# A change to a kernel

A Trainium2 kernel in raw Bass. Each change is traced through the code before it is run; then its result is given, and at the end why.

## The inputs

From the reference program:

~~~python
kernel_name = 'mk_prb_d2_jaxref_r8_f5b2c4'
~~~

The reference program's inputs, by name, type and shape:

~~~text
L0_attn_x: float32 [16, 256, 128]
L0_attn_Wq: float32 [128, 128]
L0_attn_Wk: float32 [128, 128]
L0_attn_Wv: float32 [128, 128]
L0_attn_Wo: float32 [128, 128]
L0_ffn_Wg: float32 [128, 8]
L0_ffn_bg: float32 [8]
L0_ffn_W1: float32 [8, 128, 512]
L0_ffn_b1: float32 [8, 512]
L0_ffn_W2: float32 [8, 512, 128]
L0_ffn_b2: float32 [8, 128]
L1_attn_w_qkv: float32 [128, 384]
L1_attn_w_proj: float32 [128, 128]
L1_attn_b_proj: float32 [128]
L1_ffn_W_r: float32 [128, 128]
L1_ffn_W_k: float32 [128, 128]
L1_ffn_W_v: float32 [128, 128]
L1_ffn_mu_r: float32 [128]
L1_ffn_mu_k: float32 [128]
~~~

## The kernel

This version passes the check below. Parts that the changes do not touch are left out, as marked.

~~~python
import functools
from contextlib import ExitStack
import numpy as np
import concourse.bass as bass
from concourse import mybir
P = 128
D = 128
H, DH = 16, 8
B, T = 16, 256
TOK = B * T
NT = TOK // P
GT = 4
NG = NT // GT
NE, HID, TOPK = 8, 512, 2
NC = HID // P
# ... lines 16 to 26 stand in the diff
NCONST, NKEPT = _at, CONSTS["ones"][0]
def constant_table():
    c = np.zeros((P, NCONST), np.float32)
    row, col = np.arange(P)[:, None], np.arange(P)[None, :]
    def put(name, a):
        lo, hi = CONSTS[name]
        c[:, lo:hi] = a
    put("ident", row == col)
    put("tri_incl", row <= col)
    put("tri_excl", row < col)
    put("ones", 1.0)
    put("head_mask", np.concatenate([row // DH == col // DH, row // DH == np.arange(H)[None, :]], 1))
    put("iota", col + 0 * row)
    half = DH // 2
    inv = np.float32(10000.0) ** (-np.arange(half, dtype=np.float32) / np.float32(half))
    ang = (np.arange(T, dtype=np.float32)[:, None] * inv[None, :].astype(np.float32)).astype(np.float32)
    cos, sin = np.cos(ang), np.sin(ang)
    for name, a in (("cos", np.concatenate([cos, cos], 1)), ("sin", np.concatenate([sin, -sin], 1))):
# ... lines 45 to 50 stand in the diff
    put("token_by_tile", P * np.arange(NT) + row - TOK // 2)
    return c
def build(nc, x_in, Wq, Wk, Wv, Wo, Wg, bg, W1, b1, W2, b2, w_qkv, w_proj, b_proj, W_r, W_k, W_v,
# ... lines 54 to 56 left out
    ALU, ACT, AX = mybir.AluOpType, mybir.ActivationFunctionType, mybir.AxisListType
    ds = bass.ds
    st = ExitStack()
    def sbuf(name, shape, dt=f32):
        return st.enter_context(nc.sbuf_tensor(name, shape, dt))
    def sem(name):
        return st.enter_context(nc.semaphore(name))
# ... lines 64 to 66 left out
    def const(name):
        lo, hi = CONSTS[name]
        return cst[:, lo:hi]
    def passing(name):
        lo, hi = CONSTS[name]
        return cq[:, lo - NKEPT:hi - NKEPT]
# ... lines 73 to 79 stand in the diff
    NW = 2 * D + DA
    qkv = sbuf("qkv", [P, NT * NW])
    qkv3 = qkv[:, :].rearrange("p (n c) -> p n c", c=NW)
# ... lines 83 to 85 left out
    b1T = sbuf("b1T", [P, NE * NC])
    w2_sb = sbuf("w2_sb", [P, NE * NC, D])
    wT = sbuf("wT", [P, 4, P])
    w_in = sbuf("w_in", [P, NQ])
    wqkv2 = sbuf("wqkv2", [P, 3 * D])
    wproj = sbuf("wproj", [P, D])
# ... lines 92 to 101 stand in the diff
    NSP, N8 = NS + 1, TOPK * GT
    row_no2 = sbuf("row_no2", [P, P, 2], f16)
    token = sbuf("token", [P, NG, N8], f16)
# ... lines 105 to 113 left out
    sel = [sbuf(f"sel{n}", [P, NT]) for n in range(TOPK)]
# ... lines 115 to 117 left out
    e8 = sbuf("e8", [P, 3, NE])
    e8i = sbuf("e8i", [P, 2, NE], i32)
    opened = sbuf("opened", [P, NG, NE])
# ... lines 121 to 136 left out
    HED = H * E9 * DH
    outer = [sbuf(f"outer{n}", [P, HED])[:, :] for n in range(2)]
    high = [sbuf(f"high{n}", [P, HED], f32r)[:, :] for n in range(3)]
# ... lines 140 to 144 left out
    ones_r = sbuf("ones_r", [P, P], f32r)
    cq = sbuf("cq", [P, HED])[:, :]
    cq4 = cq.rearrange("p (h e d) -> p h e d", e=E9, d=DH)
    phi_all = sbuf("phi", [P, 2 * 2 * 2 * D])
    phib = [phi_all[:, p * 4 * D:(p + 1) * 4 * D].rearrange("p (t c) -> p t c", t=2) for p in range(2)]
    def routing(b, lo, n):
        return b[:, lo * NT * NE:(lo + n) * NT * NE]
    chosen = phi_all[:, 0:TOPK * (NT + 1) * NE // 2].bitcast(bf16).rearrange("p (k a e) -> p k a e", k=TOPK, e=NE)
    oh = chosen[:, :, 1:, :]
    lg, eqs = (routing(outer[1], n, 1).rearrange("p (a e) -> p a e", e=NE) for n in (2, 3))
    masked, behind = (routing(cq, n, 1).rearrange("p (a e) -> p a e", e=NE) for n in (0, 1))
    prod = routing(cq, 2, 2).rearrange("p (k a e) -> p k a e", k=TOPK, e=NE)
    NPRE = NE * (NT + 1)
    keep, pre, places = (w1[n][:, 0:NPRE] for n in range(3))
    places = places.rearrange("p (a e) -> p a e", e=NE)
    place_of_all = w1[3][:, 0:NT * NE].rearrange("p (a e) -> p a e", e=NE)
    hot_lo = [xn[g % NB][:, :, :].rearrange("p c f -> p (c f)").bitcast(f16)
# ... lines 162 to 171 left out
        return sum(n in BY_SCALAR for n in range(g + 1)), sum(n not in BY_SCALAR for n in range(g + 1))
    sums = sbuf("sums", [P, 2, H, E9])
    rden = sbuf("rden", [P, 2 * H])[:, :].rearrange("p (t h) -> p t h", t=2)
# ... lines 175 to 188 stand in the diff
        for name in ("ln_stats", "ln_mv", "ve_ready", "rstd_part", "shift_part", "rstd_ready", "xn_ready"))
    xT_ps, xT_ready = sem("xT_ps"), sem("xT_ready")
    xn_saved = [sem(f"xn_saved{n}") for n in range(NB)]
    qk_ps, v_ps, v_raw = sem("qk_ps"), sem("v_ps"), sem("v_raw")
    route, gate_in, gate_exp, logits_read = sem("route"), sem("gate_in"), sem("gate_exp"), sem("logits_read")
# ... lines 194 to 198 left out
    rope_ready, rot_ready, rot_last, exp_part, phi_parts, phi_ready = (
        sem("rope_ready"), sem("rot_ready"), sem("rot_last"), sem("exp_part"), sem("phi_parts"), sem("phi_ready"))
# ... lines 201 to 210 left out
    rden_ready, yT_ps, yT_ready, o_ps, x_attn = (
        sem("rden_ready"), sem("yT_ps"), sem("yT_ready"), sem("o_ps"), sem("x_attn"))
# ... lines 213 to 218 left out
    def moments(v, layer, g, n):
        for k in range(GT):
            last = nc.vector.bn_stats(stats[n][:, k, :], x_sb[:, ds(g * GT + k, 1), :])
# ... lines 222 to 226 left out
    def deviation(pool, layer, g, n):
        pool.wait_ge(ln_mv[layer], g + 1)
        nc.gpsimd.tensor_tensor(ve[n][:, :], mv[n][:, :, 1], eps4[:, :], ALU.add).then_inc(ve_ready[layer], 1)
# ... lines 230 to 235 left out
        nc.gpsimd.tensor_tensor(minus[n][:, :], mv[n][:, :, 0], rstd[n][:, :], ALU.mult).then_inc(shift_part[layer], 1)
        pool.wait_ge(shift_part[layer], n_shift)
        nc.gpsimd.tensor_tensor(shift[n][:, :], zero4[:, :], minus[n][:, :], ALU.subtract).then_inc(rstd_ready[layer], 1)
    def normalise(act, layer, g, lo=0, hi=GT):
        n = g % NB
        act.wait_ge(rstd_ready[layer], g + layer)
        if g >= NB:
            if layer == 0:
                act.wait_ge(xT_ps, g - NB + 2)
                act.wait_ge(xn_saved[n], g // NB * 16)
            else:
                act.wait_ge(xT2_ps, g - NB + 1)
        for k in range(lo, hi):
            last = nc.scalar.activation(xn[n][:, k, :], x_sb[:, g * GT + k, :], ACT.Identity,
                                        scale=rstd[g][:, k:k + 1], bias=shift[g][:, k:k + 1])
        if hi == GT:
            last.then_inc(xn_ready[layer], 1)
    def normalise_first(v):
        v.wait_ge(rstd_part[0], 1)
        for k in range(GT):
            nc.vector.tensor_scalar(xn[0][:, k, :], x_sb[:, k, :], mv[0][:, k, 0:1], rstd[0][:, k:k + 1],
                                    ALU.subtract, ALU.mult).then_inc(xn_ready[0], 1)
    def keep_warm(n, bank=2):
        for _ in range(n):
            nc.tensor.matmul(ps[bank], zeros_bf[:, :], zeros_bf[:, :].unsqueeze(1).broadcast_to([P, 4, P]),
                             start=True, stop=True)
    def xT_first(pe):
        for h in range(2):
            for t in range(2):
                pe.wait_ge(xn_ready[0], 2 * h + t + 1)
                last = nc.tensor.transpose(ps[h][:, t * P:(t + 1) * P], xn[0][:, 2 * h + t, :], ident)
            last.then_inc(xT_ps, 1)
            keep_warm(1)
    def xT_tensor(pe, g, p):
        pe.wait_ge(xn_ready[0], g + GT)
        pe.wait_ge(xT_ready, max(g, 2))
        for k in range(GT):
            last = nc.tensor.transpose(ps[p][:, k * P:(k + 1) * P], xn[g % NB][:, k, :], ident)
# ... lines 274 to 295 left out
    def xT_first_scalar(act):
        for h in range(2):
            act.wait_ge(xT_ps, h + 1)
            nc.scalar.copy(xT[0][:, 2 * h:2 * h + 2, :].rearrange("p a b -> p (a b)"), ps[h][:, 0:2 * P]
                           ).then_inc(xT_ready, 1)
    def xT_scalar(act, g, p):
# ... lines 302 to 304 left out
        nc.scalar.copy(xT[p][:, :, :].rearrange("p a b -> p (a b)"), ps[p]).then_inc(xT_ready, 1)
    def values1_scalar(act, g, h):
        act.wait_ge(v_ps, g * 2 + h + 1)
        nc.scalar.copy(qkv3[:, ds(g * GT + 2 * h, 2), 2 * D:NQ],
                       ps[6 + h][:, 0:2 * NV].rearrange("p (t c) -> p t c", t=2)).then_inc(v_raw, 1)
    def by_position(name):
        return const(name).rearrange("p (t d) -> p t d", d=DH).unsqueeze(2).broadcast_to([P, 2, 2 * H, DH])
    def rope_products(v, g, h):
        v.wait_ge(qk_ps, g * 2 + h + 1)
        raw = qk_bank(g, h).rearrange("p (t h d) -> p t h d", t=2, d=DH)
        for name, a in (("cos", qkv3), ("sin", qk_exp)):
# ... lines 316 to 332 stand in the diff
        e = qk_exp[:, ds(g * GT, GT), :].rearrange("p t (h d) -> p t h d", d=DH)
        return q[:, :, :, f * half:(f + 1) * half], e[:, :, :, (1 - f) * half:(2 - f) * half]
    def rope_sum(pool, g):
        pool.wait_ge(rope_ready, g * 2 + 2)
        for f in range(2):
            a, b = rope_terms(g, f)
            last = nc.gpsimd.tensor_tensor(a, a, b, ALU.add)
        last.then_inc(rot_ready, 1)
    BY_VECTOR = (NG - 2, NG - 1)
    def rope_sum_vector(v, g, f):
        v.wait_ge(rope_ready, g * 2 + 2)
        a, b = rope_terms(g, f)
        nc.vector.tensor_tensor(a, a, b, ALU.add).then_inc(rot_last, 1)
    def exp_relu(act, g):
# ... lines 347 to 350 left out
        nc.scalar.activation(qk_exp[:, ds(g * GT, GT), :], qkv3[:, ds(g * GT, GT), 0:2 * D], ACT.Exp).then_inc(exp_part, 1)
        if g < NG - 1:
            relu(act, g)
    def relu(act, g):
        act.wait_ge(exp_part, g + 1)
        q = qkv3[:, ds(g * GT, GT), 0:2 * D]
        nc.scalar.activation(q, q, ACT.Relu).then_inc(phi_parts, 1)
    counts = ps[1][:, 0:NPRE]
    tile_ranks = ps[0][:, 0:NT * NE].rearrange("p (a e) -> p a e", e=NE)
    def rank_tensor(pe):
        pe.wait_ge(w_late_ready, 1)
        for k in range(TOPK):
            pe.wait_ge(rank_in, k + 1)
            last = nc.tensor.matmul(counts.rearrange("p (e a) -> p a e", e=NE), ones_bf[:, :], chosen[:, k, :, :],
# ... lines 365 to 367 left out
            last = nc.tensor.matmul(tile_ranks, tri_bf[:, :], oh[:, k, :, :], start=(k == 0), stop=(k == TOPK - 1))
# ... lines 369 to 371 left out
    def turns_tensor(pe):
        pe.wait_ge(turn_key, 1)
        pe.wait_ge(v_raw, NG * 2)
        nc.tensor.matmul(ps[6][:, 0:NSP], ones_r[:, :].bitcast(f32), by_turn[:, 0, :], start=True, stop=True
# ... lines 376 to 390 left out
    def slots_till(g):
        return min((g + 1) * GT * TOPK + NE - 1, NS)
# ... lines 393 to 404 left out
    def gathers_y(pool, lo, n):
        for q in range(lo, min(lo + n, NG * N8)):
            gather_y(pool, q // N8, q % N8)
    def store(sp, base, s, at):
        j, n = slot(base, s), s % NX
        sp.wait_ge(ye_ready, j + 1)
        sp.dma_start(y_dram.rearrange("(s r) d -> s r d", r=P)[ds(at, 1), :, :].rearrange("a r d -> r (a d)"), ye[n][:, :]
# ... lines 412 to 414 left out
    def load_w1(sp, base, s, e):
        j, n = slot(base, s), s % NX
        if from_(j, NX):
            sp.wait_ge(up_ps, j - NX + 1)
        sp.dma_start(w1[n][:, :], W1[ds(e, 1), :, :].rearrange("a f h -> f (a h)")).then_inc(w1_in[n], 16)
    def xg_transpose(pe, base, s):
# ... lines 421 to 425 left out
        if batches:
            pe.wait_ge(yT_ready, batches)
        nc.tensor.transpose(ps[6][:, 0:P], xg[n][:, :], ident).then_inc(xgT_ps, 1)
# ... lines 429 to 431 left out
    def up(pe, base, s):
# ... lines 433 to 437 left out
        for c in range(NC):
            last = nc.tensor.matmul(slot_bank(j)[:, c * P:(c + 1) * P], w1[n][:, c * P:(c + 1) * P], xgT[p][:, :],
                                    start=True, stop=True)
        last.then_inc(up_ps, 1)
    def down(pe, base, s, e):
        j, p = slot(base, s), s % 2
# ... lines 444 to 455 stand in the diff
        act.wait_ge(xgT_ps, j + 1)
        if from_(j, 2):
            act.wait_ge(up_ps, j - 1)
        nc.scalar.copy(xgT[p][:, :], ps[6][:, 0:P]).then_inc(xgT_ready, 1)
    def gelu(act, base, s, e):
# ... lines 461 to 464 left out
        for c in range(NC):
            last = nc.scalar.activation(hidT[p][:, c, :], slot_bank(j)[:, c * P:(c + 1) * P], ACT.Gelu_apprx_tanh,
                                        bias=b1T[:, ds(e * NC + c, 1)])
        last.then_inc(gelu_ready, 1)
    def out_copy(act, base, s):
# ... lines 470 to 473 left out
        nc.scalar.copy(ye[n][:, :], slot_bank(j)[:, 0:D]).then_inc(ye_ready, 1)
# ... lines 475 to 505 left out
    def phi(v, b, p):
        v.wait_ge(phi_parts, b // 2 + 1)
        nc.vector.scalar_tensor_tensor(out=phib[p][:, :, :], in0=qk_exp[:, ds(b * 2, 2), :], scalar=1.0,
                                       in1=qkv3[:, ds(b * 2, 2), 0:2 * D], op0=ALU.min, op1=ALU.add).then_inc(phi_ready, 1)
    def outer_of(r):
        return outer[r].rearrange("p (h e d) -> p h e d", e=E9, d=DH)
    def attn_keys(act, b, r, p):
# ... lines 513 to 516 left out
        nc.scalar.copy(outer_of(r)[:, :, DH, :], phib[p][:, r, D:2 * D].rearrange("p (h d) -> p h d", d=DH)
                       ).then_inc(den_ready, 1)
    def attn_outer(v, b, r, p):
        k = phib[p][:, r, D:2 * D].rearrange("p (h d) -> p h d", d=DH)
        vv = qkv3[:, ds(b * 2 + r, 1), 2 * D:3 * D].rearrange("p a (e h) -> p h (a e)", h=H)
# ... lines 522 to 526 left out
        nc.vector.tensor_tensor(outer_of(r)[:, :, 0:DH, :],
                                k.unsqueeze(2).broadcast_to([P, H, DH, DH]),
                                vv.unsqueeze(3).broadcast_to([P, H, DH, DH]), ALU.mult).then_inc(outer_ready, 1)
    def attn_high(act, b, r, p):
# ... lines 531 to 535 left out
        nc.scalar.copy(high[kept(r, p)], outer[r]).then_inc(high_ready, 1)
    def attn_low(v, b, r, p):
        v.wait_ge(high_ready, b * 2 + r + 1)
        n = kept(r, p)
        nc.vector.tensor_tensor(low[n], outer[r], high[n].bitcast(f32), ALU.subtract).then_inc(low_ready, 1)
    HEADS = ((0, 5), (5, 10), (10, H))
    def attn_cumsum(pe, b, r, p):
# ... lines 543 to 546 left out
        parts = [(tri_r, kept(r, p))] + ([(ones_r, kept(0, p))] if r else [])
        for n, (lo, hi) in enumerate(HEADS):
            cols = slice(lo * E9 * DH, hi * E9 * DH)
            o = ps[n][:, 0:(hi - lo) * E9 * DH]
            for m, (w, at) in enumerate(parts):
                nc.tensor.matmul(o, w[:, :], high[at][:, cols], start=(m == 0), stop=False)
                last = nc.tensor.matmul(o, w[:, :], low[at][:, cols], start=False, stop=(m == len(parts) - 1))
        last.then_inc(cum_ps, 1)
    def attn_apply(v, b, r, p):
# ... lines 556 to 560 left out
        for n, (lo, hi) in enumerate(HEADS):
            last = nc.vector.tensor_tensor(
                cq4[:, lo:hi, :, :], ps[n][:, 0:(hi - lo) * E9 * DH].rearrange("p (h e d) -> p h e d", e=E9, d=DH),
                q[:, lo:hi, :].unsqueeze(2).broadcast_to([P, hi - lo, E9, DH]), ALU.mult)
        last.then_inc(cq_ready, 1)
    def attn_sums(v, i, r):
# ... lines 567 to 569 left out
        nc.vector.tensor_reduce(sums[:, r, :, :], cq4, AX.X, ALU.add).then_inc(sums_ready, 1)
# ... lines 571 to 573 left out
    def attn_divide(v, b):
        v.wait_ge(rden_ready, b + 1)
        if from_(b, 1):
            v.wait_ge(yT_ps, b)
# ... lines 578 to 586 stand in the diff
    def attn_yT(act, b):
# ... lines 588 to 594 stand in the diff
    def attn_tokens(act, b):
        if b == 0:
            act.wait_ge(tokens_bank, 1)
        else:
            act.wait_ge(x_attn, b)
        nc.scalar.copy(ps[5][:, 0:2 * D].rearrange("p (t c) -> p t c", t=2), x_sb[:, 2 * b:2 * b + 2, :]
                       ).then_inc(tokens_put, 1)
# ... lines 602 to 607 stand in the diff
        last.then_inc(o_ps, 1)
    def attn_x(act, b):
        act.wait_ge(o_ps, b + 1)
        nc.scalar.copy(x_sb[:, 2 * b:2 * b + 2, :], ps[5][:, 0:2 * D].rearrange("p (t c) -> p t c", t=2)
                       ).then_inc(x_attn, 1)
    Y_STEP = [SUMS_AT[2 * b + 2] + 1 for b in range(B)]
# ... lines 614 to 629 left out
    at = [0]
# ... lines 631 to 665 left out
    def x1_of(g):
        return x_sb[:, ds(g * GT, GT), :].rearrange("p a c -> p (a c)")
    def combine(v, g, lo=0, hi=GT):
        def part(n, k):
            i = g * GT + n
            return nc.vector.scalar_tensor_tensor(out=x_sb[:, i, :], in0=y_moe[:, i, k, :], scalar=sel[k][:, i:i + 1],
                                                  in1=x_sb[:, i, :], op0=ALU.mult, op1=ALU.add)
        v.wait_ge(y_in[g], 16 * N8)
        v.wait_ge(x_attn, (g * GT + hi) // 2)
        for n in range(lo, hi + 1):
            if n < hi:
                part(n, 0).then_inc(x1_part, 1)
            if n > lo:
# ... lines 679 to 683 left out
    def xT2_transpose(pe, g):
# ... lines 685 to 691 left out
        for n in range(GT):
            last = nc.tensor.transpose(ps[1][:, n * P:(n + 1) * P], xn[g % NB][:, n, :], ident)
# ... lines 694 to 696 left out
    def xT2_copy(act, g, p):
# ... lines 698 to 701 left out
        nc.scalar.copy(xT2_of(p)[:, :, 1:T + 1], ps[1].rearrange("p (b t) -> p b t", t=T)).then_inc(xT2_ready, 1)
# ... lines 703 to 729 left out
    def square_keys(v, g):
# ... lines 731 to 733 left out
        nc.vector.tensor_tensor(k_act, k_relu, k_relu, ALU.mult).then_inc(kact_ready, 1)
# ... lines 735 to 741 left out
    def divide(v, g):
# ... lines 743 to 747 left out
        nc.vector.tensor_tensor(y1.rearrange("p (n h d) -> p n h d", h=H, d=DH),
                                nd_bank[:, :, 0:D].rearrange("p n (h d) -> p n h d", d=DH),
                                rcp.unsqueeze(3).broadcast_to([P, GT, H, DH]), ALU.mult).then_inc(y1_ready, 1)
    def ffn(v, g, p):
# ... lines 752 to 755 left out
        nc.vector.scalar_tensor_tensor(out=res[p], in0=tanh_r, scalar=1.0, in1=ps[5], op0=ALU.add, op1=ALU.mult
                                       ).then_inc(ffn_ready, 1)
    def add_x1(pool, g, p):
        pool.wait_ge(ffn_ready, g + 1)
        nc.gpsimd.tensor_tensor(res[p], res[p], x1_of(g), ALU.add).then_inc(rest_ready, 1)
    def finish(v, g, p):
        v.wait_ge(rest_ready, g + 1)
        v.wait_ge(pr_ps, g + 1)
        nc.vector.tensor_tensor(res[p], ps[4], res[p], ALU.add).then_inc(res_ready, 1)
    def k_scalar(act, g):
# ... lines 766 to 771 left out
        nc.scalar.copy(v_aug[:, :, 0:D], kv_bank[:, :, D:2 * D]).then_inc(v_ready, 1)
# ... lines 773 to 778 left out
    def yT1_copy(act, g):
# ... lines 780 to 782 left out
        nc.scalar.copy(yT1, ps[1]).then_inc(yT1_ready, 1)
# ... lines 784 to 788 left out
    def gate_scalar(act, g):
# ... lines 790 to 792 left out
        nc.scalar.activation(tanh_r, ps[4], ACT.Tanh, scale=0.5).then_inc(tanh_ready, 1)
# ... lines 794 to 811 left out
    def y1_transpose(pe, g):
        pe.wait_ge(y1_ready, g + 1)
        pe.wait_ge(xT2_ready, min(g + 3, NG) if isinstance(g, int) else g + 3)
        for n in range(GT):
            last = nc.tensor.transpose(ps[1][:, n * P:(n + 1) * P], y1[:, n * P:(n + 1) * P], ident)
# ... lines 817 to 829 left out
    def keys_tensor(pe, g, p):
        if from_(g, 1):
            pe.wait_ge(ffn_ready, g)
        else:
            pe.wait_ge(x_attn, B)
        nc.tensor.matmul(ps[5], wT[:, 2, :], mix_t[p][1], start=True, stop=True).then_inc(kf_ps, 1)
# ... lines 836 to 842 stand in the diff
                                    start=False, stop=(n == GT - 1), skip_group_check=True)
        last.then_inc(pr_ps, 1)
    def KV_tensor(pe, g):
# ... lines 846 to 886 left out
    LAST, LASTP, HALF = NG - 1, (NG - 1) % 2, GT // 2
    def out_half(h):
        return ps[2 * h][:, 0:HALF * P]
    yT1_last = e_k
    def last_tensor(pe):
# ... lines 892 to 901 left out
        for h in range(2):
            pe.wait_ge(y1_half, h + 1)
            for n in range(h * HALF, (h + 1) * HALF):
                last = nc.tensor.transpose(ps[2 * h + 1][:, n * P:(n + 1) * P], y1[:, n * P:(n + 1) * P], ident)
# ... lines 906 to 912 stand in the diff
            for n in range(HALF):
                last = nc.tensor.matmul(out_half(h)[:, n * P:(n + 1) * P],
                                        yT1_last[:, (h * HALF + n) * P:(h * HALF + n + 1) * P], wproj[:, :],
                                        start=False, stop=(n == HALF - 1), skip_group_check=True)
            last.then_inc(pr_half, 1)
    def last_scalar(act):
# ... lines 919 to 925 left out
        for h in range(2):
            act.wait_ge(yT1_half_ps, h + 1)
            nc.scalar.copy(yT1_last[:, h * HALF * P:(h + 1) * HALF * P], ps[2 * h + 1][:, h * HALF * P:(h + 1) * HALF * P]
                           ).then_inc(yT1_half, 1)
    def last_vector(v):
# ... lines 931 to 939 left out
        for h in range(2):
            tiles = slice(h * HALF, (h + 1) * HALF)
            nc.vector.tensor_tensor(y1[:, h * HALF * P:(h + 1) * HALF * P].rearrange("p (n h d) -> p n h d", h=H, d=DH),
                                    nd_bank[:, tiles, 0:D].rearrange("p n (h d) -> p n h d", d=DH),
                                    rcp[:, tiles, :].unsqueeze(3).broadcast_to([P, HALF, H, DH]), ALU.mult
# ... lines 945 to 947 left out
        nc.vector.tensor_tensor(res[p], res[p], x1_of(g), ALU.add).then_inc(rest_last, 1)
        finish(v, g - 1, 1 - p)
        v.wait_ge(rest_last, 1)
        for h in range(2):
            half = res[p][:, h * HALF * P:(h + 1) * HALF * P]
            v.wait_ge(pr_half, h + 1)
            nc.vector.tensor_tensor(half, out_half(h), half, ALU.add).then_inc(res_half, 1)
# ... lines 955 to 994 left out
    def place_of(eng):
        reg = eng.alloc_register("place")
        def place(j):
            eng.reg_load(reg, slot_at[0:1, ds(j, 1)])
            return eng.snap(reg, min_val=0, max_val=NS - 1)
        return place
    def expert_of(eng):
        reg = eng.alloc_register("expert")
        def expert(j):
            eng.reg_load(reg, slot_exp[0:1, ds(j, 1)])
            return eng.snap(reg, min_val=0, max_val=NE - 1)
        return expert
    with nc.Block() as block:
        @block.sync
        def _(sp):
            def load_x(g):
                tiles = slice(g * GT, (g + 1) * GT)
                sp.dma_start(x_sb[:, tiles, :],
# ... lines 1013 to 1016 left out
            sp.wait_ge(wts_in, 16 * 4)
            for g in range(2, 5):
                load_x(g)
            sp.dma_start(cq[:, 0:NCONST - NKEPT], consts[:, NKEPT:]).then_inc(passing_in, 16)
            for g in range(5, NG):
                load_x(g)
            for n, w in enumerate((Wo, W_r, W_k, W_v)):
# ... lines 1024 to 1033 stand in the diff
                sp.dma_start(xn_dram.rearrange("(n p) d -> p n d", p=P)[:, g * GT:(g + 1) * GT, :], xn[n][:, :, :]
                             ).then_inc(xn_saved[n], 16)
            def load_w2(e):
                sp.dma_start(w2_sb[:, e * NC:(e + 1) * NC, :], W2[e, :, :].rearrange("(c p) f -> p c f", p=P)
# ... lines 1038 to 1040 left out
            sp.dma_start(wqkv2[:, :], w_qkv).then_inc(late_in, 16)
            sp.dma_start(wproj[:, :], w_proj).then_inc(late_in, 16)
            for g in range(2, NG):
                save(g)
                load_w2(g - 2)
            for e in range(NG - 2, NE):
# ... lines 1047 to 1058 stand in the diff
                sp.dma_start(rows[:, lo:lo + n], x_sb[:, :, :].rearrange("p n d -> p (n d)")[:, 0:n]).then_inc(y_filled, 16)
            sp.wait_ge(exp_ready, 1)
            expert, place = expert_of(sp), place_of(sp)
            for s in range(NX):
                load_w1(sp, 0, s, expert(s))
            sp.wait_ge(idx_ready, 2)
            sp.wait_ge(y_filled, 16 * 3)
            for j in range(NX, NS + NX + 1):
                if j < NS:
                    load_w1(sp, j - j % NX, j % NX, expert(j))
                if j > NX:
                    m = j - NX - 1
                    store(sp, m - m % NX, m % NX, place(m))
            def save_out(g, p):
                sp.wait_ge(res_ready, g + 1)
                sp.dma_start(out.rearrange("b t d -> (b t) d").rearrange("(n p) d -> p n d", p=P)[:, ds(g * GT, GT), :],
# ... lines 1075 to 1077 left out
            for h in range(2):
                sp.wait_ge(res_half, h + 1)
                lo = LAST * GT + h * HALF
                sp.dma_start(out.rearrange("b t d -> (b t) d").rearrange("(n p) d -> p n d", p=P)[:, lo:lo + HALF, :],
                             res[LASTP][:, h * HALF * P:(h + 1) * HALF * P].rearrange("p (n d) -> p n d", n=HALF)
                             ).then_inc(out_done[LASTP], 16)
            for p in range(2):
                sp.wait_ge(out_done[p], 16 * (ITS + (p == LASTP)))
        @block.scalar
        def _(act):
# ... lines 1088 to 1092 left out
            nc.scalar.copy(w_in[:, 0:2 * D], ps[4][:, 0:2 * P])
            nc.scalar.copy(w_in[:, 2 * D:3 * D].rearrange("p (e h) -> p h e", h=H),
# ... lines 1095 to 1097 left out
            for g in range(NG):
                for h in range(2):
                    values1_scalar(act, g, h)
                if g == 1:
                    act.wait_ge(passing_in, 16)
                    nc.scalar.copy(ones_bf[:, :], passing("ones"))
                    nc.scalar.copy(tri_bf[:, :], passing("tri_excl"))
                if g == 2:
                    nc.scalar.copy(tri_r[:, :], passing("tri_incl"))
                    nc.scalar.copy(ones_r[:, :], passing("ones"))
                if g == 3:
                    nc.scalar.copy(token[:, :, :].rearrange("p g n -> p (g n)"), passing("token"))
                    nc.scalar.copy(row_mat[:, :], const("row_no").broadcast_to([P, P]))
                if g == 4:
                    nc.scalar.copy(row_no2[:, :, :], passing("iota").unsqueeze(2).broadcast_to([P, P, 2])
                                   ).then_inc(small_ready, 1)
# ... lines 1114 to 1116 left out
                    normalise(act, 0, g + 2)
            exp_relu(act, 0)
            act.wait_ge(w_late_ps, 1)
# ... lines 1120 to 1125 stand in the diff
            nc.scalar.copy(slot_no2[:, :, :], ps[7][:, 0:NSP].unsqueeze(2).broadcast_to([P, NSP, 2])
                           ).then_inc(slot_no_ready, 1)
            for g in BY_SCALAR:
# ... lines 1129 to 1132 left out
                for k in range(GT):
                    at = slice(k // 2, N8 // 2, GT // 2)
                    last = nc.scalar.activation(hot_val[g % NHOT][:, at, 0:n, k % 2], hot_hi[g % NHOT][:, at, 0:n, k % 2],
                                                ACT.Copy, scale=const("token_by_tile")[:, g * GT + k:g * GT + k + 1])
                last.then_inc(val_by_scalar, 1)
            act.wait_ge(gate_in, 1)
            nc.scalar.activation(masked, behind, ACT.Exp)
            nc.scalar.activation(row(6), row(1), ACT.Exp).then_inc(gate_exp, 1)
# ... lines 1141 to 1153 left out
            def odd(i):
# ... lines 1155 to 1157 left out
                if NT - 6 <= i < NT - 2:
                    lo = i % 2 * 2
                    normalise(act, 1, (i - (NT - 6)) // 2, lo, lo + 2)
                if i == 3:
                    relu(act, NG - 1)
                if i == NT:
                    act.wait_ge(warmed, 1)
# ... lines 1165 to 1170 stand in the diff
                attn_keys(act, 0, 1, 0)
            def second():
                attn_high(act, 0, 0, 0)
# ... lines 1174 to 1181 left out
        def _(pool):
            for a, x in ((mhalf[:, :], -0.5), (eps4[:, :], EPS_LN), (zero4[:, :], 0.0), (scrap["zero"], 0.0)):
                nc.gpsimd.memset(a, x).then_inc(pool_const, 1)
            pool.wait_ge(pool_const, 4)
            for g in range(5):
                deviation(pool, 0, g, g)
            for g in range(NG):
                if g not in BY_VECTOR:
# ... lines 1190 to 1196 stand in the diff
            pool.wait_ge(idx_ready, 1)
            for j in range(AHEAD):
                gather(pool, j)
# ... lines 1200 to 1211 left out
        def _(pe):
            pe.wait_ge(zeros_ready, 1)
# ... lines 1214 to 1216 left out
            for n in range(3):
                last = nc.tensor.transpose(ps[4][:, n * P:(n + 1) * P], w_raw[:, n, :], ident)
# ... lines 1219 to 1235 left out
            for n in range(4):
                nc.tensor.transpose(ps[0][:, n * P:(n + 1) * P], w_raw[:, 3 + n, :], ident)
            nc.tensor.transpose(ps[1][:, 0:NE * NC], w_raw[0:NE * NC, 7, :], ident[0:NE * NC, 0:NE * NC]
# ... lines 1239 to 1244 left out
            for g in range(NG):
# ... lines 1246 to 1250 left out
                for n in range(N8):
                    last = nc.tensor.matmul(ps[2][:, 0:opened_till], hot_lo[g][:, n // 2, :, n % 2],
                                            hot_val[g % NHOT][:, n // 2, 0:opened_till, n % 2],
                                            start=(g == 0 and n == 0), stop=False, skip_group_check=True)
# ... lines 1255 to 1276 left out
            groups(pe, group_tensor)
            last_tensor(pe)
        @block.vector
# ... lines 1280 to 1286 stand in the diff
            nc.vector.memset(chosen[:, :, 0, :], 0.0).then_inc(route, 1)
            nc.vector.memset(e8[:, 1, :], 1.0).then_inc(route, 1)
            v.wait_ge(consts_in, 16)
# ... lines 1290 to 1292 left out
            n_route = [4]
            def done(ins):
                n_route[0] += 1
                ins.then_inc(route, 1)
                v.wait_ge(route, n_route[0])
            def choose():
                def per_tile(a):
                    return a.unsqueeze(2).broadcast_to([P, NT, NE])
# ... lines 1301 to 1307 stand in the diff
                for k in range(TOPK):
                    best, at = row(k), row(2)
                    done(RED(best, cur, AX.X, ALU.max))
                    done(TT(less, cur, per_tile(best), ALU.subtract))
                    done(nc.vector.scalar_tensor_tensor(out=eqs, in0=less, scalar=0.0,
                                                        in1=per_expert(const("first")), op0=ALU.is_equal, op1=ALU.mult))
                    done(RED(at, eqs, AX.X, ALU.max))
                    TT(oh[:, k, :, :], per_expert(const("first")), per_tile(at), ALU.is_equal).then_inc(rank_in, 1)
                    if k == 0:
                        v.wait_ge(rank_in, 1)
                        done(nc.vector.scalar_tensor_tensor(out=masked, in0=oh[:, 0, :, :], scalar=-BIG,
                                                            in1=behind, op0=ALU.mult, op1=ALU.add))
                        cur, less = masked, lg
                v.wait_ge(route, 4)
# ... lines 1322 to 1331 left out
            v.wait_ge(small_ready, 1)
            choose()
            TS(one_mu[:, :], mu[:, :], -1.0, 1.0, ALU.mult, ALU.add)
# ... lines 1335 to 1337 left out
            done(nc.vector.tensor_tensor_scan(pre, keep, counts, 0.0, ALU.mult, ALU.add))
            by_expert = pre.rearrange("p (e a) -> p e a", e=NE)
            done(TS(e8i[:, 0, :], by_expert[:, :, NT], float(P - 1), None, ALU.add))
            done(TS(e8i[:, 1, :], e8i[:, 0, :], 7, None, ALU.logical_shift_right))
            ends = e8[:, 0, :]
            done(nc.vector.tensor_tensor_scan(ends, e8[:, 1, :], e8i[:, 1, :], 0.0, ALU.mult, ALU.add))
            done(TT(e8[:, 1, :], ends, e8i[:, 1, :], ALU.subtract))
            nc.vector.scalar_tensor_tensor(out=places, in0=e8[:, 1, :].unsqueeze(1).broadcast_to([P, NT + 1, NE]),
                                           scalar=float(P), in1=by_expert.rearrange("p e a -> p a e"),
                                           op0=ALU.mult, op1=ALU.add).then_inc(places_ready, 1)
            v.wait_ge(places_ready, 1)
            v.wait_ge(rank_ps, 1)
            done(TT(place_of_all, tile_ranks, places[:, 0:NT, :], ALU.add))
            done(TT(prod, place_of_all.unsqueeze(1).broadcast_to([P, TOPK, NT, NE]), oh, ALU.mult))
            with nc.allow_low_precision(reason="whole numbers below 2 ** 14"):
                done(RED(ranki[:, 0, :, :], prod, AX.X, ALU.add))
            done(TS(ranki[:, 2, :, :], ranki[:, 0, :, :], P - 1, None, ALU.bitwise_and))
# ... lines 1355 to 1358 left out
            done(TT(e8[:, 2, :], const("row_no").broadcast_to([P, NE]), ends, ALU.is_ge))
            TS(opened[:, :, :], places[:, GT:NT + 1:GT, :], const("rows_in_front"), None, ALU.is_le)
            done(RED(slot_col[:, :], e8[:, 2, :], AX.X, ALU.add))
            RED(turn[:, 1:2], opened[:, :, :], AX.XY, ALU.add)
            TS(expert_bf[:, :], slot_col[:, :], float(NE - 1), None, ALU.min)
            done(TS(turn[:, 0:1], slot_col[:, :], float(NE - 1), None, ALU.min))
            TS(ranki[:, 1, :, :], ranki[:, 0, :, :], 7, None, ALU.logical_shift_right)
            done(nc.vector.scalar_tensor_tensor(out=turn[:, 2:3], in0=turn[:, 0:1], scalar=-float(NG * P),
                                                in1=const("row_no"), op0=ALU.mult, op1=ALU.add))
            done(nc.vector.scalar_tensor_tensor(out=turn[:, 3:4], in0=turn[:, 1:2], scalar=float(P), in1=turn[:, 2:3],
                                                op0=ALU.mult, op1=ALU.add))
            TS(by_turn[:, 0, :], ident[:, 0:NSP], turn[:, 3:4], None, ALU.mult).then_inc(turn_key, 1)
            done(position(pos_hi, 1))
# ... lines 1372 to 1374 left out
            for n in range(NB):
                v.wait_ge(xn_saved[n], 16 * (NG // NB))
            def hot(o, numbers, n, at):
                return TT(o, numbers[:, 0:n, :].unsqueeze(1).broadcast_to([P, N8 // 2, n, 2]), pairs(at, n), ALU.is_equal)
            def pairs(a, n):
                return a.rearrange("p (j t) -> p j t", t=2).unsqueeze(2).broadcast_to([P, N8 // 2, n, 2])
# ... lines 1381 to 1387 left out
            def rows_hot(g):
                if g >= NB:
                    v.wait_ge(tab_ps, g - NB + 1)
# ... lines 1391 to 1393 left out
            done(TS(by_turn[:, 1, :], ps[6][:, 0:NSP], turn[:, 3:4], None, ALU.is_lt))
            done(RED(turn[:, 4:5], by_turn[:, 1, :], AX.X, ALU.add))
# ... lines 1396 to 1404 left out
            for g in range(NG):
                if g not in BY_SCALAR:
# ... lines 1407 to 1410 left out
                    TT(hot_val[g % NHOT][:, :, 0:n, :], hot_hi[g % NHOT][:, :, 0:n, :], pairs(token[:, g, :], n), ALU.mult
                       ).then_inc(val_by_vector, 1)
                if 1 <= g <= NG - NB:
                    rows_hot(g + NB - 1)
                if g + NHOT < NG:
                    slots_hot(g + NHOT)
            v.wait_ge(route, n_route[0])
# ... lines 1418 to 1420 left out
            TS(slot_tok[:, :], ps[2][:, 0:NS], float(TOK // 2), None, ALU.add).then_inc(idx_ready, 1)
            v.wait_ge(slots_ps, 1)
            nc.vector.tensor_copy(slot_at[:, :], ps[7][0:1, 0:NS]).then_inc(idx_ready, 1)
            rope_sum_vector(v, NG - 2, 1)
# ... lines 1425 to 1432 stand in the diff
                done(nc.vector.scalar_tensor_tensor(out=row(9), in0=row(8), scalar=EPS_GATE, in1=row(7), op0=ALU.add, op1=ALU.add))
# ... lines 1434 to 1439 stand in the diff
                if till(b, B - 2):
                    attn_outer(v, b + 1, r, 1 - p)
                attn_sums(v, i, r)
                if r == 1:
                    attn_reciprocal(v, b)
                    attn_divide(v, b)
                if till(b, B - 2):
                    attn_low(v, b + 1, r, 1 - p)
# ... lines 1448 to 1453 stand in the diff
            gates()
            for r in range(2):
                attn_low(v, 0, r, 0)
# ... lines 1457 to 1462 stand in the diff
                        x1_moments(v, g)
                if b == B - 2:
                    for p in range(2):
# ... lines 1466 to 1476 left out
def kernel(**inputs):
# ... lines 1478 to 1487 left out
    out = nc.dram_tensor("out_0", (B, T, D), mybir.dt.float32, kind="ExternalOutput").ap()
# ... lines 1489 to 1491 left out
~~~

## The check

Each version is built for the chip and then run in the instruction-level simulator with its race detector on. The run must end, and the outputs must be finite and agree with the reference within bounds. A version can fail by a data race, a semaphore race, a deadlock, NaN or inf, wrong values, a read of memory that it has not written, or a refusal by the build. The simulator fills memory that was never written with NaN and refuses most reads of bytes that still belong to an earlier tile.

## Change 1, to the kernel above

~~~diff
--- before.py
+++ after.py
@@ -16,11 +16,12 @@
 NS = TOK * TOPK // P + NE - 1
 EPS_LN, EPS_DEN, EPS_GATE = 1e-5, 1e-6, 1e-8
 BIG = 3.0e38
-BIASP, NBIAS = NE * D, NE * D + D
+BIASP, NBIAS = 2 * D, 3 * D
+NGR = 4 * 2 * NE
 CONSTS = {}
 _at = 0
 for _name, _n in (("ident", P), ("head_mask", P + H), ("cos", 2 * DH), ("sin", 2 * DH), ("first", NE),
-                  ("row_no", 1), ("rows_in_front", 1), ("token_by_tile", NT),
+                  ("row_no", 1), ("low_row", 1), ("rows_in_front", 1), ("token_by_tile", NT),
                   ("ones", P), ("tri_incl", P), ("tri_excl", P), ("iota", P), ("token", NT * TOPK)):
     CONSTS[_name] = (_at, _at + _n)
     _at += _n
@@ -45,6 +46,7 @@
         put(name, a.reshape(2, P, DH).transpose(1, 0, 2).reshape(P, -1))
     put("first", NE - np.arange(NE))
     put("row_no", row)
+    put("low_row", row // 32 % 2)
     put("rows_in_front", P * row)
     n = np.arange(NT * TOPK)
     put("token", P * (n // (GT * TOPK) * GT + n % GT) + row - TOK // 2)
@@ -73,7 +75,8 @@
     ident = const("ident")
     x_sb = sbuf("x_sb", [P, NT, D])
     NB = 4
-    xn = [sbuf(f"xn{p}", [P, GT, D]) for p in range(NB)]
+    xn_all = sbuf("xn_all", [P, NB, GT, D])
+    xn = [xn_all[:, p, :, :] for p in range(NB)]
     xT = [sbuf(f"xT{p}", [P, GT, P]) for p in range(2)]
     NQ = 3 * D + NE
     DA = D + H
@@ -92,10 +95,7 @@
     mu = sbuf("mu", [P, 2])
     one_mu = sbuf("one_mu", [P, 2])
     bg_sb = sbuf("bg_sb", [P, NE])
-    bias_sp = sbuf("bias_sp", [P, NBIAS // P])
-    bias_rest = sbuf("bias_rest", [P, 2, NBIAS // P])
-    bias_part = sbuf("bias_part", [P, 3, NBIAS // P], bf16)
-    bias3 = sbuf("bias3", [P, NBIAS], bf16)
+    bias = sbuf("bias", [P, NBIAS], f32r)
     ones_bf = sbuf("ones_bf", [P, P], bf16)
     tri_bf = sbuf("tri_bf", [P, P], bf16)
     zeros_bf = sbuf("zeros_bf", [P, P], bf16)
@@ -175,14 +175,20 @@
     def row(n):
         return r32[:, n, :]
     y_tok, yT0 = sbuf("y_tok", [P, 2 * D])[:, :], sbuf("yT0", [P, 2 * P])[:, :]
+    gT = sbuf("gT", [P, P], f32r)
+    bias_high_of = high[2][:, 0:NBIAS]
+    bias_raw = phi_all[:, 4 * D:4 * D + NBIAS]
+    gate_row = xn_all[:, 2:4, :, :].rearrange("p n c f -> p (n c f)")
+    gate_parts = gate_row.bitcast(f32r).rearrange("p (b c s f) -> p b c s f", b=B, c=2, s=2)
+    gate_of_all = yT0[:, 0:NT * NE].rearrange("p (a e) -> p a e", e=NE)
     ps_all = st.enter_context(nc.psum_tensor("banks", [P, 8 * 512], f32))
     ps = [ps_all[:, n * 512:(n + 1) * 512] for n in range(8)]
     consts_in, passing_in, wts_in, late_in = sem("consts_in"), sem("passing_in"), sem("wts_in"), sem("late_in")
     x_loaded = [sem(f"x_loaded{g}") for g in range(NG)]
     w_late_in, w_late_ps, w_late_ready = sem("w_late_in"), sem("w_late_ps"), sem("w_late_ready")
     wT_ps, wT_ready = sem("wT_ps"), sem("wT_ready")
-    bias_in, bias_split, bias_rows = sem("bias_in"), sem("bias_split"), sem("bias_rows")
-    small_ready, pool_const, warmed, bias_zero = sem("small_ready"), sem("pool_const"), sem("warmed"), sem("bias_zero")
+    bias_in, bias_loaded, bias_ready = sem("bias_in"), sem("bias_loaded"), sem("bias_ready")
+    small_ready, pool_const, warmed, gates_split = sem("small_ready"), sem("pool_const"), sem("warmed"), sem("gates_split")
     zeros_ready = sem("zeros_ready")
     ln_stats, ln_mv, ve_ready, rstd_part, shift_part, rstd_ready, xn_ready = (
         [sem(f"{name}{layer}") for layer in range(2)]
@@ -316,17 +322,12 @@
             last = nc.vector.tensor_tensor(a[:, ds(g * GT + 2 * h, 2), 0:2 * D].rearrange("p t (h d) -> p t h d", d=DH),
                                            raw, by_position(name), ALU.mult)
         last.then_inc(rope_ready, 1)
-    def split_biases(pool):
-        pool.wait_ge(bias_in, 16 * 5)
-        nc.gpsimd.tensor_copy(bias_part[:, 0, :], bias_sp[:, :]).then_inc(bias_split, 1)
-        pool.wait_ge(bias_split, 1)
-        nc.gpsimd.tensor_tensor(bias_rest[:, 0, :], bias_sp[:, :], bias_part[:, 0, :], ALU.subtract).then_inc(bias_split, 1)
-        pool.wait_ge(bias_split, 2)
-        nc.gpsimd.tensor_copy(bias_part[:, 1, :], bias_rest[:, 0, :]).then_inc(bias_split, 1)
-        pool.wait_ge(bias_split, 3)
-        nc.gpsimd.tensor_tensor(bias_rest[:, 1, :], bias_rest[:, 0, :], bias_part[:, 1, :], ALU.subtract).then_inc(bias_split, 1)
-        pool.wait_ge(bias_split, 4)
-        nc.gpsimd.tensor_copy(bias_part[:, 2, :], bias_rest[:, 1, :]).then_inc(bias_split, 1)
+    def bias_high(act):
+        act.wait_ge(bias_loaded, 16 * 18)
+        nc.scalar.activation(bias_high_of, bias_raw, ACT.Copy, scale=const("low_row")).then_inc(bias_ready, 1)
+    def bias_parts(pool):
+        pool.wait_ge(bias_ready, 1)
+        nc.gpsimd.tensor_tensor(bias[:, :], bias_raw, bias_high_of.bitcast(f32), ALU.subtract).then_inc(bias_ready, 1)
     def rope_terms(g, f):
         half = DH // 2
         q = qkv3[:, ds(g * GT, GT), 0:2 * D].rearrange("p t (h d) -> p t h d", d=DH)
@@ -444,12 +445,10 @@
         pe.wait_ge(gelu_ready, j + 1)
         if not from_(j, 1):
             pe.wait_ge(w2_in, 16 * NE)
-            pe.wait_ge(bias_rows, 16 * 6)
         y = slot_bank(j)[:, 0:D]
-        nc.tensor.matmul(y, ones_bf[:, :], bias3[:, ds(e * D, D)], start=True, stop=False)
         for c in range(NC):
             last = nc.tensor.matmul(y, hidT[p][:, c, :], w2_sb[:, ds(e * NC + c, 1), :],
-                                    start=False, stop=(c == NC - 1))
+                                    start=(c == 0), stop=(c == NC - 1))
         last.then_inc(down_ps, 1)
     def xgT_copy(act, base, s):
         j, p = slot(base, s), s % 2
@@ -578,9 +577,12 @@
         nc.vector.scalar_tensor_tensor(out=y_tok.rearrange("p (t h e) -> p t h e", t=2, e=DH),
                                        in0=rden.unsqueeze(3).broadcast_to([P, 2, H, DH]), scalar=1.0 / EPS_DEN,
                                        in1=sums[:, :, :, 0:DH], op0=ALU.min, op1=ALU.mult).then_inc(y_ready, 1)
-    Y_COLS = slice(P, 3 * P)
     def attn_transpose(pe, b):
         pe.wait_ge(y_ready, b + 1)
+        if b == 0:
+            pe.wait_ge(gates_split, 1)
+        if b % 2 == 0:
+            nc.tensor.transpose(ps[6][:, 3 * P:4 * P], gate_row[:, b * NGR:(b + 2) * NGR], ident)
         for t in range(2):
             last = nc.tensor.transpose(ps[6][:, P + t * P:P + (t + 1) * P], y_tok[:, t * P:(t + 1) * P], ident)
         last.then_inc(yT_ps, 1)
@@ -588,7 +590,9 @@
         act.wait_ge(yT_ps, b + 1)
         if from_(b, 1):
             act.wait_ge(o_ps, b)
-        nc.scalar.copy(yT0, ps[6][:, Y_COLS]).then_inc(yT_ready, 1)
+        if b % 2 == 0:
+            nc.scalar.copy(gT[:, :], ps[6][:, 3 * P:4 * P])
+        nc.scalar.copy(yT0, ps[6][:, P:3 * P]).then_inc(yT_ready, 1)
     def attn_tokens_bank(pe):
         nc.tensor.matmul(ps[5][:, 0:2 * D], zeros_bf[:, :], zeros_bf[:, :].unsqueeze(1).broadcast_to([P, 2, P]),
                          start=True, stop=False, skip_group_check=True).then_inc(tokens_bank, 1)
@@ -602,6 +606,11 @@
     def attn_project(pe, b):
         pe.wait_ge(tokens_put, b + 1)
         pe.wait_ge(yT_ready, b + 1)
+        if b == 0:
+            pe.wait_ge(bias_ready, 2)
+        rows = slice(b % 2 * NGR, (b % 2 + 1) * NGR)
+        nc.tensor.matmul(ps[5][:, 0:2 * D], gT[rows, :], bias[rows, 0:2 * D], start=False, stop=False,
+                         skip_group_check=True)
         for t in range(2):
             last = nc.tensor.matmul(ps[5][:, t * D:(t + 1) * D], yT0[:, t * P:(t + 1) * P], wT[:, 0, :],
                                     start=False, stop=True, skip_group_check=True)
@@ -836,7 +845,7 @@
     def project2_tensor(pe, g):
         pe.wait_ge(yT1_ready, g + 1)
         pe.wait_ge(tanh_ready, min(g + 2, NG) if isinstance(g, int) else g + 2)
-        nc.tensor.matmul(ps[4], ones_bf[:, :], bias3[:, BIASP:BIASP + D].unsqueeze(1).broadcast_to([P, GT, D]),
+        nc.tensor.matmul(ps[4], ones_r[:, :], bias[:, BIASP:NBIAS].unsqueeze(1).broadcast_to([P, GT, D]),
                          start=True, stop=False, skip_group_check=True)
         for n in range(GT):
             last = nc.tensor.matmul(ps[4][:, n * P:(n + 1) * P], yT1[:, n * P:(n + 1) * P], wproj[:, :],
@@ -906,7 +915,7 @@
             last.then_inc(yT1_half_ps, 1)
         project2_tensor(pe, g - 1)
         for h in range(2):
-            nc.tensor.matmul(out_half(h), ones_bf[:, :], bias3[:, BIASP:BIASP + D].unsqueeze(1).broadcast_to([P, HALF, D]),
+            nc.tensor.matmul(out_half(h), ones_r[:, :], bias[:, BIASP:NBIAS].unsqueeze(1).broadcast_to([P, HALF, D]),
                              start=True, stop=False, skip_group_check=True)
         for h in range(2):
             pe.wait_ge(yT1_half, h + 1)
@@ -1024,10 +1033,16 @@
                 sp.dma_start(w_raw[:, 3 + n, :], w).then_inc(w_late_in, 16)
             sp.dma_start(w_raw[0:NE * NC, 7, :], b1.rearrange("e (c p) -> (e c) p", p=P)).then_inc(w_late_in, 16)
             sp.dma_start(bg_sb[:, :], bg.rearrange("(a e) -> a e", a=1).broadcast_to([P, NE])).then_inc(bias_in, 16)
-            sp.dma_start(bias_sp[:, 0:BIASP // P], b2.rearrange("e h -> (e h)").rearrange("(p c) -> p c", p=P)).then_inc(bias_in, 16)
-            sp.dma_start(bias_sp[:, BIASP // P:NBIAS // P], b_proj.rearrange("(p c) -> p c", p=P)).then_inc(bias_in, 16)
             sp.dma_start(mu[:, 0:1], mu_r.rearrange("(p c) -> p c", p=P)).then_inc(bias_in, 16)
             sp.dma_start(mu[:, 1:2], mu_k.rearrange("(p c) -> p c", p=P)).then_inc(bias_in, 16)
+            sp.wait_ge(zeros_ready, 2)
+            for q in range(P // (2 * NE)):
+                for t in range(2):
+                    lo = (2 * q + t) * NE
+                    sp.dma_start(bias_raw[lo:lo + NE, t * D:(t + 1) * D], b2).then_inc(bias_loaded, 16)
+            for lo in (0, 32):
+                sp.dma_start(bias_raw[lo:lo + 1, BIASP:NBIAS], b_proj.rearrange("(a c) -> a c", a=1)
+                             ).then_inc(bias_loaded, 16)
             def save(g):
                 n = g % NB
                 sp.wait_ge(xn_ready[0], g + GT)
@@ -1047,12 +1062,6 @@
                 load_w2(e)
             for g in range(NG):
                 sp.wait_ge(x_loaded[g], 16)
-            sp.wait_ge(bias_split, 5)
-            sp.wait_ge(bias_zero, 1)
-            for n in range(3):
-                for lo, hi in ((0, BIASP), (BIASP, NBIAS)):
-                    sp.dma_start(bias3[n:n + 1, lo:hi].rearrange("a (p c) -> a p c", p=P),
-                                 bias_part[:, n, lo // P:hi // P]).then_inc(bias_rows, 16)
             rows = y_dram.rearrange("(p r) d -> p (r d)", p=P)
             for lo in range(0, NS * D, NT * D):
                 n = min(NT * D, NS * D - lo)
@@ -1120,6 +1129,7 @@
             nc.scalar.copy(wT[:, 0:3, :].rearrange("p a b -> p (a b)"), ps[0][:, 0:3 * P])
             nc.scalar.activation(wT[:, 3, :], ps[0][:, 3 * P:4 * P], ACT.Copy, scale=0.5)
             nc.scalar.copy(b1T[:, :], ps[1][:, 0:NE * NC]).then_inc(w_late_ready, 1)
+            bias_high(act)
             for g in range(1, NG - 2):
                 exp_relu(act, g)
             act.wait_ge(slots_ps, 1)
@@ -1165,6 +1175,7 @@
                     nc.scalar.activation(scrap["scalar"], scrap["zero"], ACT.Exp)
             def first():
                 act.wait_ge(pool_const, 4)
+                act.wait_ge(bias_ready, 2)
                 nc.scalar.activation(scrap["scalar"], scrap["zero"], ACT.Gelu_apprx_tanh).then_inc(warmed, 1)
                 attn_tokens(act, 0)
                 attn_keys(act, 0, 0, 0)
@@ -1190,7 +1201,7 @@
                     rope_sum(pool, g)
                 if g + 5 < NG:
                     deviation(pool, 0, g + 5, g + 5)
-            split_biases(pool)
+            bias_parts(pool)
             pool.wait_ge(logits_read, 1)
             for n in range(NB):
                 pool.wait_ge(xn_saved[n], 16 * (NG // NB))
@@ -1280,7 +1291,7 @@
         def _(v):
             TT, TS, RED = nc.vector.tensor_tensor, nc.vector.tensor_scalar, nc.vector.tensor_reduce
             nc.vector.memset(zeros_bf[:, :], 0.0).then_inc(zeros_ready, 1)
-            nc.vector.memset(bias3[:, :], 0.0).then_inc(bias_zero, 1)
+            nc.vector.memset(bias_raw, 0.0).then_inc(zeros_ready, 1)
             nc.vector.memset(keep, 1.0).then_inc(route, 1)
             v.wait_ge(route, 1)
             nc.vector.memset(keep.rearrange("p (e a) -> p e a", e=NE)[:, :, 0:1], 0.0).then_inc(route, 1)
@@ -1301,7 +1312,7 @@
                 def per_expert(a):
                     return a.unsqueeze(1).broadcast_to([P, NT, NE])
                 v.wait_ge(v_raw, NT // 2)
-                v.wait_ge(bias_in, 16 * 5)
+                v.wait_ge(bias_in, 16 * 3)
                 TT(lg, qkv3[:, :, 3 * D:NQ], per_expert(bg_sb[:, :]), ALU.add).then_inc(logits_read, 1)
                 v.wait_ge(logits_read, 1)
                 cur, less = lg, behind
@@ -1425,8 +1436,13 @@
             rope_products(v, NG - 1, 1)
             for f in range(2):
                 rope_sum_vector(v, NG - 1, f)
+            both = TT(oh[:, 0, :, :], oh[:, 0, :, :], oh[:, 1, :, :], ALU.add)
+            n_route[0] += 1
+            both.then_inc(route, 1)
             v.wait_ge(gate_exp, 1)
-            done(RED(row(5), masked, AX.X, ALU.add))
+            RED(row(5), masked, AX.X, ALU.add)
+            v.wait_ge(route, n_route[0])
+            done(TT(gate_of_all, masked, oh[:, 0, :, :], ALU.mult))
             def gates():
                 done(nc.vector.reciprocal(row(8), row(5)))
                 done(TT(row(7), row(6), row(8), ALU.mult))
@@ -1434,6 +1450,12 @@
                 done(nc.vector.reciprocal(row(3), row(9)))
                 TT(sel[0][:, :], row(8), row(3), ALU.mult)
                 done(TT(sel[1][:, :], row(7), row(3), ALU.mult))
+                done(TT(gate_of_all, gate_of_all, sel[0][:, :].unsqueeze(2).broadcast_to([P, NT, NE]), ALU.mult))
+            def split_gates():
+                whole = yT0[:, 0:NT * NE].rearrange("p (b f) -> p b f", b=B).unsqueeze(2).broadcast_to([P, B, 2, 2 * NE])
+                done(nc.vector.tensor_copy(gate_parts[:, :, :, 0, :], whole))
+                TT(gate_parts[:, :, :, 1, :], whole, gate_parts[:, :, :, 0, :].bitcast(f32), ALU.subtract
+                   ).then_inc(gates_split, 1)
             def tile(b, r, p):
                 i = b * 2 + r
                 attn_apply(v, b, r, p)
@@ -1448,6 +1470,8 @@
                 if r == 1 and till(b, B - 3):
                     phi(v, b + 2, p)
             for b in range(2):
+                if b == 1:
+                    v.wait_ge(bias_ready, 2)
                 phi(v, b, b)
             for r in range(2):
                 attn_outer(v, 0, r, 0)
@@ -1457,6 +1481,8 @@
             for b in range(B):
                 for r in range(2):
                     tile(b, r, b % 2)
+                    if b == 0 and r == 1:
+                        split_gates()
                     if 2 * b + r in READY_AT:
                         g = READY_AT.index(2 * b + r)
                         combine(v, g)
~~~

### Trace

1. The diff, hunk by hunk.
   - NBIAS becomes 384, BIASP 256, NGR 64; column `low_row` joins `cst`.
   - `xn` becomes four views of `xn_all`.
   - `bias` (f32r) replaces `bias_sp`, `bias_rest`, `bias_part` and `bias3`.
   - New: `gT`, and views on `high[2]`, `phi_all[:, 512:896]`, `xn_all[:, 2:4]` and `yT0`. Semaphores are renamed.
   - `split_biases` gives way to `bias_high` (scalar) and `bias_parts` (pool).
   - `down` loses its bias matmul and the `bias_rows` wait.
   - `attn_transpose` and `attn_yT` gain bank 6 columns 384:512; `attn_project` gains a bank 5 matmul.
   - `project2_tensor` and `last_tensor` use `ones_r` and `bias`.
   - Sync: 18 `bias_loaded` DMAs, `bias_in` down to 3, the `bias3` DMAs gone.
   - Scalar and vector: new waits, a `bias_raw` memset, the `both` sum, `gate_of_all`, `split_gates`.

2. Space. `bias` adds 1536 bytes and `gT` 512. The removed buffers freed 36 + 72 + 54 + 2304 bytes. The total shrinks.

3. Constants. `low_row` sits before "ones", so NKEPT and NCONST both rise by one and `passing` keeps its offsets. The passing part is 512 + 64 = 576 columns, below the 1152 of `cq`.

4. Who writes `bias_raw` first? `nc.vector.memset(bias_raw, 0.0)` is the second `zeros_ready` increment, and sync waits for 2. The loop has q 0..7 and t 0..1: q=0 writes rows 0:8 at columns 0:128 and rows 8:16 at 128:256; q=7, t=1 writes rows 120:128. Two `b_proj` rows, 0 and 32, follow. That is 16 + 2 = 18 DMAs, and the wait is `16 * 18`, the full total, so no partial count is trusted. `bias_in` now has `bg`, `mu_r` and `mu_k`, three, matching the printed wait `16 * 3`.

5. Does `bias_raw` overlap the routing masks? `chosen` takes 2·33·8/2 = 264 columns of `phi_all`; `bias_raw` starts at 512. The later writer is `phib[1]` in `phi(v, 1, 1)`, and `v.wait_ge(bias_ready, 2)` stands before it. Closed by that wait.

6. `high[2]` as scratch. Scalar writes it and increments `bias_ready` to 1, pool waits for 1, reads and increments to 2. Scalar's `first()` waits for 2 before any `attn_high`. Whether other routing scratch uses `high[2]` is in the left-out lines 162 to 171. Pool is reached after `rope_sum` of groups 0..5, which depend on vector and scalar work issued earlier; no cycle shows.

7. Arithmetic of the split. Rows with row//32 even have scale 0, so `bias` is the raw value rounded to f32r. Odd ones hold raw minus rounded, the low part. A 64-row block is c·32 + s·16 + t·8 + e: c picks bias high or low, s picks gate high or low, t the tile. `gate_parts` has 16·2·2·16 = 1024 columns, exactly `xn_all[:, 2:4]`. Row 16q + 8t + e holds b2[e] at columns t·D, so each tile receives only its own gates. For `b_proj`, rows 0 and 32 give high plus low through `ones_r`, all other rows being zero from the memset.

8. Are the gate values right? `masked` after Exp is exp(behind), which is 1 at the best expert and exp(row(1)) at the second. Multiplying by `oh0 + oh1` and then `sel[0] = row8/row9` gives sel0 and row6·row8/row9 = sel1. The sum of masks is 0 or 1, exact in bf16. The bias thus enters `x_sb` through the projection, and `combine` adds the bias-free expert output. The total is unchanged.

9. Same-engine read-after-write dependencies on vector, which the Trainium skill's VectorE page says the DRAIN does not make safe. `both` increments `route`; `RED(row(5), ...)` stands between; then `v.wait_ge(route, n_route[0])` precedes the read of `oh[:, 0]`. `RED` has no increment, but `done(TT(gate_of_all...))` behind it is waited on before `gates()` reads row(5). In `gates()`, `sel[0]` is followed by `done(...sel[1]...)` before its use. In `split_gates` the high part is `done` before the subtraction.

10. `xn_all[:, 2:4]` held `hot_lo` for groups 2, 3, 6 and 7. `slot_tok` is made from `ps[2]` on vector, long before `split_gates`; its table wait lies in the left-out lines 1418 to 1420. The saves were waited on with `xn_saved`. Later, the printed `odd(i)` for i = 26..29 normalises layer 1 groups 0 and 1 only, that is `xn[0]` and `xn[1]`. The last gate transpose is b=14, columns 896:1024. Where groups 2 and 3 are normalised is left out, so the printed lines show no overwrite ahead of it.

11. `yT0` holds the gates until `split_gates`, after tile (0,1). Could scalar overwrite it earlier? `attn_yT(0)` waits for `yT_ps` 1, which follows `pe.wait_ge(gates_split, 1)`. Ordered.

12. Does that wait make a cycle? Vector must finish tile (0,1), whose `attn_low(1,1)` needs `high_ready` 4 from scalar. A cycle would follow if scalar queued `attn_yT(0)` before `attn_high(1,1)`, or if PE queued the transpose before cumsum (0,1). The latter is excluded, since `y_ready` 1 already needs that cumsum. For the former, `Y_STEP` is `SUMS_AT[2 * b + 2] + 1`, which places batch 0 one step after `SUMS_AT[2]`, and scalar likely queues `attn_high(1,1)` ahead of that. No cycle is seen.

13. `gT` reuse. It is written at even b after `o_ps` reaches b, so the project of b−1 is complete. PE reads it after `yT_ready`, incremented by the second scalar copy; the Trainium skill's PSUM page calls ScalarE's queue strict FIFO. At b=1, rows 64:128 of both operands are used, a legal start partition. Bank 6 columns 384:512 are overwritten only after `attn_project(b−1)` waited for `yT_ready`.

14. Bank 5. The zero matmul with `start=True` set the bits, scalar seeds the tokens, and the new `start=False` matmul adds 256 columns before the projection. Bank 4 starts with `ones_r`, all f32r, 512 columns. In `down`, `start=(c == 0)` replaces the bias matmul's start; a stale bank is not accumulated.

15. `bias` at the projections is covered by `pe.wait_ge(bias_ready, 2)` at b=0, and the later `project2_tensor` follows on the same queue. `ones_r` was made by scalar before `bias_high`. Pool and scalar operands of the split are all SBUF.

16. Weighing. The riskiest new access is the gate store in `xn_all[:, 2:4]` with `yT0`, closed on the printed lines by `pe.wait_ge(gates_split, 1)`. What remains open rests on unseen lines: other users of `high[2]`, and the layer 1 normalise of groups 2 and 3. The printed lines show no fault, so the forecast is that the version passes.

Verdict before the run: it passes the check (chance of passing: 77 in 100).

### Result

The version passed the check.

## Why change 1 passed

A near version failed with a data race:

~~~text
RaceCondition: Serialization hazard (Pool instruction with Q7 core 2 reading SBUF partitions 32-47 then Pool instruction with Q7 core 0 reading SBUF partitions 32-47): the earlier instruction is Pool instruction #51 and engine Pool is only synchronized with Pool instructions through #45 when the current instruction issues; two Q7 cores both reading, or both writing, the same 16 SBUF partitions at the same time can corrupt data and hang the Pool engine (seen on trn2 hardware). Make the Pool engine wait for the earlier instruction's completion before it issues the current one.
Earlier instruction:
[cut]
~~~

From that version to this one (the hunks that bear on the fault; 4 others are left out):

~~~diff
--- before.py
+++ after.py
@@ -47,4 +47,5 @@
     put("first", NE - np.arange(NE))
     put("row_no", row)
+    put("low_row", row // 32 % 2)
     put("rows_in_front", P * row)
     n = np.arange(NT * TOPK)
@@ -176,4 +177,5 @@
     y_tok, yT0 = sbuf("y_tok", [P, 2 * D])[:, :], sbuf("yT0", [P, 2 * P])[:, :]
     gT = sbuf("gT", [P, P], f32r)
+    bias_high_of = high[2][:, 0:NBIAS]
     bias_raw = phi_all[:, 4 * D:4 * D + NBIAS]
     gate_row = xn_all[:, 2:4, :, :].rearrange("p n c f -> p (n c f)")
@@ -323,11 +325,8 @@
     def bias_high(act):
         act.wait_ge(bias_loaded, 16 * 18)
-        nc.scalar.copy(bias[:, :], bias_raw).then_inc(bias_ready, 1)
-    def bias_low(pool):
+        nc.scalar.activation(bias_high_of, bias_raw, ACT.Copy, scale=const("low_row")).then_inc(bias_ready, 1)
+    def bias_parts(pool):
         pool.wait_ge(bias_ready, 1)
-        for lo in (32, 96):
-            rows = slice(lo, lo + 32)
-            nc.gpsimd.tensor_tensor(bias[rows, :], bias_raw[rows, :], bias[rows, :].bitcast(f32), ALU.subtract
-                                    ).then_inc(bias_ready, 1)
+        nc.gpsimd.tensor_tensor(bias[:, :], bias_raw, bias_high_of.bitcast(f32), ALU.subtract).then_inc(bias_ready, 1)
     def rope_terms(g, f):
         half = DH // 2
@@ -1177,4 +1176,5 @@
             def first():
                 act.wait_ge(pool_const, 4)
+                act.wait_ge(bias_ready, 2)
                 nc.scalar.activation(scrap["scalar"], scrap["zero"], ACT.Gelu_apprx_tanh).then_inc(warmed, 1)
                 attn_tokens(act, 0)
@@ -1202,5 +1202,5 @@
                 if g + 5 < NG:
                     deviation(pool, 0, g + 5, g + 5)
-            bias_low(pool)
+            bias_parts(pool)
             pool.wait_ge(logits_read, 1)
             for n in range(NB):
~~~

The weak place is the Pool step of the bias split. The checker numbers the Q7 cores from the operand's start partition. Two unfinished Pool instructions must therefore not have different cores both reading, or both writing, the same 16 partitions.

The near version ran `for lo in (32, 96)` on `bias[rows, :]`. With a start of 32, core 0 reads partitions 32-47. A Pool instruction starting at 0 gives those partitions to core 2. That is the message's pair. Its later member is the `lo = 32` subtraction. Instruction #51 is likely one of the last `rope_sum`, which starts at 0, though the message does not name it. `pool.wait_ge(bias_ready, 1)` waits for scalar, so Pool was synchronized only through #45.

The passing line is `nc.gpsimd.tensor_tensor(bias[:, :], bias_raw, bias_high_of.bitcast(f32), ALU.subtract)`. It starts at partition 0, so core 2 keeps 32-47 in both instructions and no extra wait is needed. The `low_row` scale makes this possible. It zeroes the subtrahend on even 32-row blocks and leaves the rounded value on odd ones, so one full-height subtraction gives both parts. The scratch in `high[2]` is guarded by `act.wait_ge(bias_ready, 2)` in `first()`. The rule comes from the message.

On a chip. No chip run of this version is shown, and a pass in the simulator leaves that open.

The trace in hindsight. The forecast was right, but no step tested the risk that broke the near version. Step 15 checks the memory of the split's Pool operands ("are all SBUF"), not their start partitions or the Pool instructions in front. Steps 5 and 7 did close the reuse of `phi_all` and the arithmetic, which recount correctly, as do 264, 576 and 896:1024. Step 6 closed only the order of scalar and Pool on `high[2]`. Steps 6, 10 and 12 rest partly on left-out lines, as the trace says for 6 and 10. So does step 13's claim on bank 6: the queue order of `attn_project` against the next `attn_transpose` is not printed. The result settles, for the simulator only, the doubts on `high[2]`, on the gate store in `xn_all[:, 2:4]` and on the step 12 cycle.

To carry over. When a change adds a Pool compute instruction, compare its operands' start partitions with those of the Pool instructions it is not yet synchronized with: a start of 32 behind a start of 0 whose operand reaches partitions 32-47 puts two Q7 cores on the same 16 partitions, a hazard if both read or both write them. A wait on another engine's semaphore need not cover them.
